# A change to a kernel

A Trainium2 kernel in raw Bass. Each change is traced through the code before it is run; then its result is given, and at the end why.

## The inputs

From the reference program:

~~~python
kernel_name = 'mk_perceiver_d4_seqx_r4_d57b8e'
~~~

The reference program's inputs, by name, type and shape:

~~~text
x: float32 [1, 128, 256]
ctx_1024: float32 [1, 12544, 256]
fside_SxS2_0: float32 [128, 12544]
fside_BxS2_0: float32 [1, 12544]
mask_BxS2_ik0: int32 [1, 12544]
mask_Bx1x1xS2_fk0: float32 [1, 1, 1, 12544]
L0_xattn_q_w: float32 [256, 256]
L0_xattn_q_b: float32 [256]
L0_xattn_k_w: float32 [256, 256]
L0_xattn_k_b: float32 [256]
L0_xattn_v_w: float32 [256, 256]
L0_xattn_v_b: float32 [256]
L0_attn_Wq: float32 [256, 256]
L0_attn_bq: float32 [256]
L0_attn_Wk: float32 [256, 256]
L0_attn_bk: float32 [256]
L0_attn_Wv: float32 [256, 256]
L0_attn_bv: float32 [256]
L0_ffn_Wg: float32 [256, 16]
L0_ffn_bg: float32 [16]
L0_ffn_w1: float32 [16, 256, 256]
L0_ffn_b1: float32 [16, 1]
L0_ffn_w2: float32 [16, 256, 256]
L0_ffn_b2: float32 [16, 1]
L0_ffn_w3: float32 [16, 256, 256]
L0_ffn_b3: float32 [16, 1]
L1_xattn_Wk: float32 [256, 256]
L1_xattn_bk: float32 [256]
L1_xattn_Wv: float32 [256, 256]
L1_xattn_bv: float32 [256]
L1_xattn_Wq: float32 [256, 256]
L1_xattn_bq: float32 [256]
L1_xattn_Wo: float32 [256, 256]
L1_xattn_bo: float32 [256]
L1_attn_Wq: float32 [256, 256]
L1_attn_Wk: float32 [256, 256]
L1_attn_Wv: float32 [256, 256]
L1_attn_Wb: float32 [256, 4]
L1_attn_conv_q_w: float32 [256, 4]
L1_attn_conv_k_w: float32 [256, 4]
L1_attn_conv_v_w: float32 [256, 4]
L1_attn_ms_w3: float32 [256, 3]
L1_attn_ms_w15: float32 [256, 15]
L1_attn_ms_w31: float32 [256, 31]
L1_attn_kernel_mix_w: float32 [192, 64]
L1_attn_channel_mixer_w: float32 [256, 256]
L1_attn_fusion_w1: float32 [268, 512]
L1_attn_fusion_b1: float32 [512]
L1_attn_fusion_w2: float32 [512, 12]
L1_attn_fusion_b2: float32 [12]
L1_attn_o_norm_w: float32 [64]
L1_attn_Wo: float32 [256, 256]
L1_ffn_gate_w: float32 [256, 8]
L1_ffn_w1: float32 [8, 256, 512]
L1_ffn_b1: float32 [8, 512]
L1_ffn_ln1_g: float32 [8, 512]
L1_ffn_ln1_b: float32 [8, 512]
L1_ffn_w2: float32 [8, 512, 256]
L1_ffn_b2: float32 [8, 256]
L1_ffn_ln_g: float32 [256]
L1_ffn_ln_b: float32 [256]
L2_xattn_wq: float32 [256, 256]
L2_xattn_bq: float32 [256]
L2_xattn_wk: float32 [256, 256]
L2_xattn_bk: float32 [256]
L2_xattn_wv: float32 [256, 256]
L2_xattn_bv: float32 [256]
L2_xattn_wo: float32 [256, 256]
L2_xattn_bo: float32 [256]
L2_attn_W: float32 [256, 768]
L2_ffn_w1: float32 [256, 1024]
L2_ffn_b1: float32 [1024]
L2_ffn_w2: float32 [1024, 256]
L2_ffn_b2: float32 [256]
L3_xattn_Wq: float32 [256, 256]
L3_xattn_bq: float32 [256]
L3_xattn_Wk: float32 [256, 256]
L3_xattn_bk: float32 [256]
L3_xattn_Wv: float32 [256, 256]
L3_xattn_bv: float32 [256]
L3_xattn_Wo: float32 [256, 256]
L3_xattn_bo: float32 [256]
L3_attn_ln_w: float32 [256]
L3_attn_ln_b: float32 [256]
L3_attn_w_qkv: float32 [768, 256]
L3_attn_w_out: float32 [256, 256]
L3_ffn_centroids: float32 [8, 256]
L3_ffn_ln_g: float32 [8, 256]
L3_ffn_ln_b: float32 [8, 256]
L3_ffn_w1: float32 [8, 1024, 256]
L3_ffn_b1: float32 [8, 1024]
L3_ffn_w2: float32 [8, 256, 1024]
L3_ffn_b2: float32 [8, 256]
~~~

## The kernel

This version passes the check below. Parts that the changes do not touch are left out, as marked.

~~~python
from contextlib import ExitStack
import numpy as np
import concourse.bass as bass
from concourse import mybir
F32 = mybir.dt.float32
I32 = mybir.dt.int32
F32R = mybir.dt.float32r
ALU = mybir.AluOpType
ACT = mybir.ActivationFunctionType
AX = mybir.AxisListType.X
P = 128
D = 256
# ... lines 13 to 15 left out
HD = D // HX
HPC = P // HD
# ... lines 18 to 25 left out
    def sem(self, name):
        if name not in self.sems:
            self.sems[name] = self.nc.alloc_semaphore(f"{self.name}_{name}")
        return self.sems[name]
# ... lines 30 to 65 left out
class BlockKeys(Module):
    SLOT = 2 * HD
    SLOTS = 3
    ROWS = SLOTS * SLOT
    PAIRS = P // SLOT
# ... lines 71 to 73 left out
    def lay_out(self, st):
        sb = self.sb
        self.held, self.first = Module(self.nc, self.name + "_early"), st["ctx"]
        self.wq, self.wv = sb("wq", [P, DC, D]), sb("wv", [P, DC, D])
        self.bias_k = sb("bias_k", [P, DC])
        self.bias_q, self.bias_scaled = sb("bias_q", [self.ROWS, HX // 2]), sb("bias_scaled", [self.ROWS, HX // 2])
# ... lines 80 to 88 left out
        w, sem = self.w, self.sem
# ... lines 90 to 92 left out
        w, sem = self.w, self.sem
# ... lines 94 to 98 left out
        at = bass.ds(b * KB, nk)
# ... lines 100 to 105 left out
    def prepare(self, e):
        sem, wk, ctx = self.sem, self.first[:, :, KB:KB + D], self.first[:, :, 0:KB]
# ... lines 108 to 110 left out
        e.tensor_tensor(self.wk_part[:, LOW], wk, self.wk_part[:, HIGH].bitcast(F32), ALU.subtract).then_inc(sem("k_weights_split"), 1)
# ... lines 112 to 115 left out
        e.tensor_tensor(self.ctx_part[:, 0, LOW], ctx, self.ctx_part[:, 0, HIGH].bitcast(F32), ALU.subtract).then_inc(sem("first_ctx_split"), 1)
# ... lines 117 to 119 left out
        e.tensor_tensor(self.wv_part[:, LOW], self.wv[:], self.wv_part[:, HIGH].bitcast(F32), ALU.subtract).then_inc(sem("v_weights_split"), 1)
        e.memset(self.v[:, :, :, :, HD:VW], 0.0).then_inc(sem("v_zero"), 1)
    def prepare_more(self, e):
        sem = self.sem
# ... lines 124 to 133 left out
        e.tensor_tensor(self.ctx_part[:, 1, LOW], self.ctx[:, 1], self.ctx_part[:, 1, HIGH].bitcast(F32), ALU.subtract).then_inc(sem("ctx_split"), 1)
# ... lines 135 to 139 left out
        sem = self.sem
# ... lines 141 to 148 left out
        sem = self.sem
# ... lines 150 to 158 left out
        sem = self.sem
# ... lines 160 to 163 left out
    def keys_low(self, e, part):
        sem = self.sem
        e.wait_ge(sem("k_high"), part + 1)
        e.scalar_tensor_tensor(self.kT[:, 0, LOW, part], self.banks[part][:], self.bias_k[:, part:part + 1],
                               self.kT[:, 0, HIGH, part].bitcast(F32), ALU.add, ALU.subtract).then_inc(sem("proj_copied"), 1)
    def values_out(self, e, n, bank):
        sem = self.sem
# ... lines 171 to 175 left out
    def stack_pair(self, e, odd, pair, nk, landed):
        for slot, (_, part) in enumerate(PRODUCTS):
            e.dma_start(self.k_stack[slot * self.SLOT:(slot + 1) * self.SLOT, odd, pair::self.PAIRS, 0:nk].bitcast(F32),
                        self.kT[pair * self.SLOT:(pair + 1) * self.SLOT, odd, part, :, 0:nk].bitcast(F32)
# ... lines 180 to 184 left out
def cross_attention(nc, st, m):
    w, sb, ps, sem = m.w, m.sb, m.ps, m.sem
# ... lines 187 to 194 left out
    SLOT, SLOTS, ROWS, PAIRS = m.SLOT, m.SLOTS, m.ROWS, m.PAIRS
    wq, bias_k, bias_q, wk_part, wv_part = m.wq, m.bias_k, m.bias_q, m.wk_part, m.wv_part
    ctx, ctx_part, kT, k_stack, v = m.ctx, m.ctx_part, m.kT, m.k_stack, m.v
    raw, pad, mask = m.raw, m.pad, m.mask
    q_full = sb("q_full", [ROWS, HX // 2, P])
    q_stack = sb("q_stack", [ROWS, HX, P], F32R)
    neg_max = sb("neg_max", [P, 2, HX])
    max_step = sb("max_step", [P, HX])
    alpha = sb("alpha", [P, HX])
    prob = sb("prob", [P, P_RING, KB])
    probT = sb("probT", [P, PT_RING, KB])
    oT = sb("oT", [P, 4, P])
    acc = sb("acc", [P, HX, VW])
    rsum = sb("rsum", [P, HX])
    o = sb("o", [P, D])
    o2T = sb("o2T", [P, DC, P])
    p_s = [ps(f"p_s{i}") for i in range(S_RING)]
    p_t = [ps(f"p_t{i}") for i in range(T_RING)]
    p_proj, p_oT = ps("p_proj"), ps("p_oT")
    STACKED = SLOTS * PAIRS * 16
    LAST = NBLK
    keys = lambda b: TAIL if isinstance(b, int) and b == LAST else KB
    def loads(b, odd):
        return b // 2 + 1 if isinstance(b, int) else (b - odd) // 2 + 1
    def in_register(eng, value):
        return value if isinstance(value, int) else eng.to_reg(value)
    def lagging(b, odd, step, lag):
        h = step - lag
        if h >= 0:
            return (b, odd, h) if h < HX else None
        return None if isinstance(b, int) and b == 0 or h < -HX else (b - 1, 1 - odd, h + HX)
    def over_blocks(eng, body, peeled=0):
        body(0, 0)
        body(1, 1)
        with eng.Fori(1, (NBLK - peeled) // 2) as pair:
            body(pair * 2, 0)
            body(pair * 2 + 1, 1)
        for b in range(NBLK - peeled, LAST + 1):
            body(b, b % 2)
    def copied(h):
        return "probT_copied_dve" if h % HX in DVE_COPIES else "probT_copied_act"
    def copies(b, h):
        mine = [i for i in range(HX) if copied(i) == copied(h)]
        return b * len(mine) + len([i for i in mine if i <= h]) if h >= 0 else \
            b * len(mine) - len([i for i in mine if i - HX > h])
    def copy_turned(e, copy, b, odd, h):
        nk = keys(b)
        e.wait_ge(sem("turned"), b * HX + h + 1)
        if not (isinstance(b, int) and b == 0 and h < PT_RING):
            e.wait_ge(sem("valued"), b * 4 + h // 4 - 1)
        copy(probT[:, h % PT_RING, 0:nk], p_t[h % T_RING][:, 0:nk]).then_inc(sem(copied(h)), 1)
    with nc.Block() as block:
        @block.gpsimd
        def _(e):
            clear_last(e, st["last"])
        @block.sync
        def _(e):
            ctx_dram = w["ctxT"].rearrange("(c p) n -> p c n", p=P)
            def load(b, odd):
                nk = keys(b)
                if not (isinstance(b, int) and b == 2):
                    e.wait_ge(sem("ctx_split"), b - 2)
                e.dma_start(ctx[:, odd, :, 0:nk], ctx_dram[:, :, bass.ds(b * KB, nk)]).then_inc(sem(f"ctx_loaded_{odd}"), 16)
                e.wait_ge(sem("mask_made"), b - 1)
                m.load_masks(e, b, odd, nk)
            def stack_k(b, odd):
                nk = keys(b)
                split, used = in_register(e, b * 4 + 2), in_register(e, (b - 1) * HX)
                e.wait_ge(sem("proj_copied"), split)
                if not (isinstance(b, int) and b < 2):
                    e.wait_ge(sem("scored"), used)
                for pair in range(PAIRS):
                    m.stack_pair(e, odd, pair, nk, f"k_stacked_{odd}")
            def body(b, odd):
                if not (isinstance(b, int) and b + 2 > LAST):
                    load(b + 2, odd)
                if not (isinstance(b, int) and b == LAST):
                    stack_k(b + 1, 1 - odd)
            e.dma_start(bias_v[:], w["bv"]).then_inc(sem("out_weights"), 16)
            e.dma_start(wo[:], w["wo"].rearrange("(c p) n -> p c n", p=P)).then_inc(sem("out_weights"), 16)
            e.dma_start(bias_o[:], w["bo"]).then_inc(sem("out_weights"), 16)
# ... lines 276 to 281 stand in the diff
                used = in_register(e, (b - 1) * 4)
                e.wait_ge(sem("v_ones"), 1)
                e.wait_ge(sem("projected"), used)
                high, low = ctx_part[:, odd, HIGH, :, 0:nk], ctx_part[:, odd, LOW, :, 0:nk]
                e.tensor_copy(high, ctx[:, odd, :, 0:nk]).then_inc(sem("ctx_high"), 1)
                e.wait_ge(sem("ctx_high"), b - 1)
                e.tensor_tensor(low, ctx[:, odd, :, 0:nk], high.bitcast(F32), ALU.subtract).then_inc(sem("ctx_split"), 1)
            def make_mask(b, odd):
                nk = keys(b)
                e.wait_ge(sem(f"mask_loaded_{odd}"), loads(b, odd) * 32)
                if not (isinstance(b, int) and b < 2):
                    used = in_register(e, (b - 1) * HX)
                    e.wait_ge(sem("v_ones"), 1)
                    e.wait_ge(sem("maxed"), used)
                e.tensor_tensor(mask[:, odd, 0:nk], raw[:, odd, 0:nk], pad[:, odd, 0:nk], ALU.add).then_inc(sem("mask_made"), 1)
# ... lines 297 to 304 stand in the diff
            over_blocks(e, body)
        @block.tensor
        def _(e):
            keep_busy(e, p_oT, ident, 9)
            e.wait_ge(sem("normed"), 1)
            for c in range(DC):
                i = e.transpose(p_t[0][:, c * P:(c + 1) * P], xn[:, c * P:(c + 1) * P], ident[:])
            i.then_inc(sem("xn_turned"), 1)
            def project(b, odd, part, half=None):
                nk = keys(b)
                halves = (0, 1) if half is None or part < 2 else (half,)
                if part == 0:
                    e.wait_ge(sem("ctx_split"), b)
                if 0 in halves:
                    e.wait_ge(sem("proj_copied"), b * 4 + part)
                if part == 2 and 0 in halves and not (isinstance(b, int) and b < 2):
                    e.wait_ge(sem("added"), b - 1)
                steps = [(a, c, c == 0 and a == PRODUCTS[0], c == DC - 1 and a == PRODUCTS[-1])
                         for a in PRODUCTS for c in range(DC)]
                if part < 2:
                    for (wp, cp), c, start, stop in steps:
                        i = e.matmul(p_proj[:, 0:nk], wk_part[:, wp, c, part * P:(part + 1) * P],
                                     ctx_part[:, odd, cp, c, 0:nk], start=start, stop=stop)
                if part >= 2:
                    i = None
                    for t in halves:
                        k0 = ((part - 2) * 2 + t) * P
                        if k0 < nk:
                            for (wp, cp), c, start, stop in steps:
                                i = e.matmul(p_proj[:, t * D:(t + 1) * D], ctx_part[:, odd, cp, c, k0:k0 + P],
                                             wv_part[:, wp, c, :], start=start, stop=stop)
                if 1 in halves:
                    if i is None:
                        e.nop().then_inc(sem("projected"), 1)
                    else:
                        i.then_inc(sem("projected"), 1)
            def scores(b, odd, h):
                nk = keys(b)
                if not (isinstance(b, int) and b == 0 and h < S_RING):
                    e.wait_ge(sem("exped"), b * HX + h - S_RING + 1)
                e.matmul(p_s[h % S_RING][:, 0:nk], q_stack[0:ROWS, h, :], k_stack[0:ROWS, odd, h // 2, 0:nk],
                         start=True, stop=True).then_inc(sem("scored"), 1)
            def turn(b, odd, h):
                nk = keys(b)
                e.wait_ge(sem("exped"), b * HX + h + 1)
                if not (isinstance(b, int) and b == 0 and h < T_RING):
                    e.wait_ge(sem(copied(h - T_RING)), copies(b, h - T_RING))
                for t in range(nk // P):
                    i = e.transpose(p_t[h % T_RING][:, t * P:(t + 1) * P], prob[:, h % P_RING, t * P:(t + 1) * P], ident[:])
                i.then_inc(sem("turned"), 1)
            def values(b, odd, g):
                nk = keys(b)
                if g == 0:
                    e.wait_ge(sem("proj_copied"), (b + 1) * 4)
                    if not (isinstance(b, int) and b == 0):
                        e.wait_ge(sem("oT_copied"), b)
                last_of = {copied(h): h for h in range(4 * g, 4 * g + 4)}
                for h in last_of.values():
                    e.wait_ge(sem(copied(h)), copies(b, h))
                for t in range(nk // P):
                    for s in range(4):
                        h = 4 * g + s
                        i = e.matmul(p_oT[VW * s:VW * s + VW, g * P:(g + 1) * P], v[:, odd, t, h, :],
                                     probT[:, h % PT_RING, t * P:(t + 1) * P], start=t == 0, stop=t == nk // P - 1)
                i.then_inc(sem("valued"), 1)
            def turn_out(b, projected):
                e.wait_ge(sem("oT_copied"), b + 1)
                e.wait_ge(sem("proj_copied"), projected)
                if not (isinstance(b, int) and b == 0):
                    e.wait_ge(sem("added"), b)
                for g in range(4):
                    i = e.transpose(p_proj[:, g * P:(g + 1) * P], oT[:, g, :], ident[:])
                i.then_inc(sem("o_turned"), 1)
            def behind(b, odd, step):
                at = lagging(b, odd, step, TURN_LAG)
                if at:
                    turn(*at)
                at = lagging(b, odd, step, VALUE_LAG)
                if at and at[2] % 4 == 0:
                    values(at[0], at[1], at[2] // 4)
                if step % HX == OUT_STEP:
                    at = lagging(b, odd, step, HX + OUT_STEP)
                    if at:
                        turn_out(at[0], 4 * NBLK + 4 if step > HX or isinstance(b, int) and b == LAST else 4 * b + 6)
            def body(b, odd):
                first, last = isinstance(b, int) and b == 0, isinstance(b, int) and b == LAST
# ... lines 391 to 397 stand in the diff
                        e.wait_ge(sem(f"k_stacked_{odd}"), (loads(b, odd) - (1 - odd)) * STACKED)
                    scores(b, odd, h)
                    behind(b, odd, h)
                    for part, half in (FIRST_PROJECT_STEPS if first else PROJECT_STEPS).get(h, ()) if not last else ():
                        project(b + 1, 1 - odd, part, half)
            def project_q(pairs):
                for pair in pairs:
                    for slot in range(SLOTS):
                        for c in range(DC):
                            i = e.matmul(p_t[pair // 4][slot * SLOT:(slot + 1) * SLOT, pair % 4 * P:(pair % 4 + 1) * P],
                                         wq[:, c, pair * SLOT:(pair + 1) * SLOT], xnT[:, c, :], start=c == 0, stop=c == DC - 1)
                i.then_inc(sem("q_made"), 1)
            keep_busy(e, p_oT, ident, 4)
            e.wait_ge(sem("q_weights"), 32)
            e.wait_ge(sem("xnT_copied"), 1)
            project_q(range(0, 4))
            project_q(range(4, 8))
            keep_busy(e, p_oT, ident, 8)
            over_blocks(e, body)
            for step in range(HX, HX + DRAIN):
                behind(LAST, LAST % 2, step)
            keep_busy(e, p_s[0], ident, 8)
            e.wait_ge(sem("o_final"), 1)
            for c in range(DC):
                i = e.transpose(p_t[0][:, c * P:(c + 1) * P], o[:, c * P:(c + 1) * P], ident[:])
            i.then_inc(sem("o2_turned"), 1)
            keep_busy(e, p_s[0], ident, 4)
            e.wait_ge(sem("o2T_copied"), 1)
            e.wait_ge(sem("out_weights"), 48)
            for c in range(DC):
                i = e.matmul(p_proj[:, 0:D], o2T[:, c, :], wo[:, c, :], start=c == 0, stop=c == DC - 1)
            i.then_inc(sem("out_made"), 1)
        @block.scalar
        def _(e):
            e.wait_ge(sem("stats"), 2)
            e.activation(rstd[:, 0:1], rstd[:, 1:2], ACT.Sqrt).then_inc(sem("root"), 1)
            def copy_proj(b, odd, part):
                nk = keys(b)
                e.wait_ge(sem("projected"), b * 4 + part + 1)
                if part < 2:
                    e.activation(kT[:, odd, HIGH, part, 0:nk], p_proj[:, 0:nk], ACT.Identity,
                                 bias=bias_k[:, part:part + 1]).then_inc(sem("k_high"), 1)
                    return
                else:
                    t0 = (part - 2) * 2
                    nt = min(2, max(nk // P - t0, 0))
                    if nt:
                        i = e.activation(v[:, odd, t0:t0 + nt, :, 0:HD],
                                         p_proj[:, 0:nt * D].rearrange("p (t h d) -> p t h d", t=nt, h=HX), ACT.Copy)
                    else:
                        i = e.nop()
                i.then_inc(sem("proj_copied"), 1)
            def body(b, odd):
                first, last = isinstance(b, int) and b == 0, isinstance(b, int) and b == LAST
                nk = keys(b)
                copy_steps = FIRST_COPY_STEPS if first else PROJ_COPY_STEPS
                for h in range(HX):
                    e.wait_ge(sem("maxed"), b * HX + h + 1)
                    if not (first and h < P_RING):
                        e.wait_ge(sem("turned"), b * HX + h - P_RING + 1)
                    e.activation(prob[:, h % P_RING, 0:nk], p_s[h % S_RING][:, 0:nk], ACT.Exp,
                                 bias=neg_max[:, odd, h:h + 1], scale=-1.0).then_inc(sem("exped"), 1)
                    if h in copy_steps and not last:
                        copy_proj(b + 1, 1 - odd, copy_steps.index(h))
                    behind(b, odd, h)
            def behind(b, odd, step):
                if step % HX == ALPHA_STEP:
                    at = lagging(b, odd, step, HX + ALPHA_STEP)
                    if at:
                        rise(at[0])
                at = lagging(b, odd, step, COPY_LAG)
                if at and at[2] not in DVE_COPIES:
                    copy_turned(e, e.copy, *at)
            def rise(b):
                e.wait_ge(sem("stepped"), b + 1)
                if not (isinstance(b, int) and b == 0):
                    e.wait_ge(sem("scaled"), b)
                e.activation(alpha[:], max_step[:], ACT.Exp).then_inc(sem("alpha"), 1)
            e.wait_ge(sem("q_bias_scaled"), 1)
            e.wait_ge(sem("q_made"), 2)
            for pair in range(4, 8):
                e.activation(q_full[:, pair, :], p_t[1][0:ROWS, pair % 4 * P:(pair % 4 + 1) * P], ACT.Identity,
                             bias=m.bias_scaled[:, pair:pair + 1], scale=float(HD) ** -0.5).then_inc(sem("q_copied_act"), 1)
            over_blocks(e, body)
            for step in range(HX, HX + DRAIN):
                behind(LAST, LAST % 2, step)
            next_root(e, st)
        @block.vector
        def _(e):
            e.bn_stats(stats[:], x[:]).then_inc(sem("bn"), 1)
            e.memset(neg_max[:], BIG).then_inc(sem("acc_zero"), 1)
            e.wait_ge(sem("bn"), 1)
            e.bn_aggr(mean_var[:], stats[:]).then_inc(sem("stats"), 1)
            e.wait_ge(sem("stats"), 1)
            e.tensor_scalar(rstd[:, 1:2], mean_var[:, 1:2], 1e-5, None, ALU.add).then_inc(sem("stats"), 1)
            e.wait_ge(sem("root"), 1)
            e.reciprocal(rstd[:, 1:2], rstd[:, 0:1]).then_inc(sem("bn"), 1)
            e.wait_ge(sem("bn"), 2)
            e.tensor_scalar(xn[:], x[:], mean_var[:, 0:1], rstd[:, 1:2], ALU.subtract, ALU.mult).then_inc(sem("normed"), 1)
            e.memset(acc[:], 0.0).then_inc(sem("acc_zero"), 1)
            def k_low(b, odd, part):
                nk = keys(b)
                e.wait_ge(sem("k_high"), b * 2 + part + 1)
                e.scalar_tensor_tensor(kT[:, odd, LOW, part, 0:nk], p_proj[:, 0:nk], bias_k[:, part:part + 1],
                                       kT[:, odd, HIGH, part, 0:nk].bitcast(F32), ALU.add,
                                       ALU.subtract).then_inc(sem("proj_copied"), 1)
            e.wait_ge(sem("xn_turned"), 1)
            e.tensor_copy(xnT[:].rearrange("p c n -> p (c n)"), p_t[0][:, 0:D]).then_inc(sem("xnT_copied"), 1)
            e.wait_ge(sem("q_weights"), 32)
            e.wait_ge(sem("q_made"), 1)
            for pair in range(4):
# ... lines 509 to 528 stand in the diff
                nk = keys(b)
                e.wait_ge(sem("mask_made"), b + 1)
                for h in range(HX):
                    made, raised = in_register(e, b * HX + h + 1), in_register(e, (b - 1) * HX + h + 1)
                    e.wait_ge(sem("acc_zero"), 2)
                    if not first:
                        e.wait_ge(sem("maxed"), raised)
                        if h == 0:
                            e.wait_ge(sem("stepped"), b)
                    e.wait_ge(sem("scored"), made)
# ... lines 539 to 548 stand in the diff
                    behind(b, odd, h)
                if not first:
                    e.wait_ge(sem("alpha"), b)
                e.wait_ge(sem("maxed"), (b + 1) * HX)
                e.tensor_tensor(max_step[:], neg_max[:, odd, :], neg_max[:, 1 - odd, :], ALU.subtract).then_inc(sem("stepped"), 1)
            def behind(b, odd, step):
                if step % HX == OT_COPY_STEP:
                    at = lagging(b, odd, step, HX + OT_COPY_STEP)
                    if at:
                        copy_oT(at[0])
                if step % HX == ADD_STEP:
                    at = lagging(b, odd, step, HX + ADD_STEP)
                    if at:
                        accumulate(at[0])
                at = lagging(b, odd, step, COPY_LAG)
                if at and at[2] in DVE_COPIES:
                    copy_turned(e, e.tensor_copy, *at)
            def copy_oT(b):
                e.wait_ge(sem("valued"), (b + 1) * 4)
                if not (isinstance(b, int) and b == 0):
                    e.wait_ge(sem("o_turned"), b)
                e.tensor_copy(oT[:].rearrange("p g n -> p (g n)"), p_oT[:]).then_inc(sem("oT_copied"), 1)
            def accumulate(b):
                e.wait_ge(sem("alpha"), b + 1)
                if not (isinstance(b, int) and b == 0):
                    e.wait_ge(sem("added"), b)
                a = acc[:, :, 0:HD + 1]
                e.tensor_tensor(a, a, alpha[:].unsqueeze(2).broadcast_to([P, HX, HD + 1]), ALU.mult).then_inc(sem("scaled"), 1)
                e.wait_ge(sem("scaled"), b + 1)
                e.wait_ge(sem("o_turned"), b + 1)
                e.tensor_tensor(a, a, p_proj[:].rearrange("p (h d) -> p h d", h=HX)[:, :, 0:HD + 1], ALU.add).then_inc(sem("added"), 1)
            over_blocks(e, body)
            for step in range(HX, HX + DRAIN):
                behind(LAST, LAST % 2, step)
            e.wait_ge(sem("added"), LAST + 1)
            e.reciprocal(rsum[:], acc[:, :, HD]).then_inc(sem("rsum"), 1)
            e.wait_ge(sem("rsum"), 1)
            e.tensor_tensor(o[:].rearrange("p (h d) -> p h d", h=HX), acc[:, :, 0:HD],
                            rsum[:].unsqueeze(2).broadcast_to([P, HX, HD]), ALU.mult).then_inc(sem("rsum"), 1)
            e.wait_ge(sem("rsum"), 2)
            e.wait_ge(sem("out_weights"), 48)
            e.tensor_tensor(o[:], o[:], bias_v[:], ALU.add).then_inc(sem("o_final"), 1)
            e.wait_ge(sem("o_final"), 1)
            e.wait_ge(sem("o2_turned"), 1)
            e.tensor_copy(o2T[:].rearrange("p c n -> p (c n)"), p_t[0][:, 0:D]).then_inc(sem("o2T_copied"), 1)
            e.tensor_tensor(x[:], x[:], bias_o[:], ALU.add).then_inc(sem("x_biased"), 1)
            e.wait_ge(sem("x_biased"), 1)
            e.wait_ge(sem("out_made"), 1)
            e.tensor_tensor(x[:], x[:], p_proj[:, 0:D], ALU.add)
    m.end(st["last"], clear_now=True)
NT = 7
KB2 = NT * P
HALF = KB2 // 2
NB = NKEYS // KB2
QUADS = 4
SLOTS = 8
WAVES = 16
LAG = 8
RING = 3
GROUP = 64
MROWS = 112
TOP, MASK = 3 * HD, 3 * HD + 2
HIGH, LOW = 0, 1
PRODUCTS = ((HIGH, HIGH), (HIGH, LOW), (LOW, HIGH))
FIRST_KEYS = (0, 2, 1, 3)
EARLY_QUADS = 2
class TurnedKeys(Module):
    def __init__(self, nc, name, w, mask_kind):
        super().__init__(nc, name)
        self.w, self.mask_kind = w, mask_kind
        self.mask_dram = nc.dram_tensor(f"{name}_mask_dram", [2, NKEYS], F32R, kind="Internal").ap() if mask_kind else None
    def lay_out(self):
        sb = self.sb
        self.wk_part, self.wv_part = (sb(n, [P, 2, DC, D], F32R) for n in ("wk_part", "wv_part"))
        self.bias_k, self.bias_q = sb("bias_k", [P, DC]), sb("bias_q", [1, D])
        self.ones, self.minus = sb("ones", [2, P]), sb("minus", [2, P], F32R)
        self.kT = sb("kT_even", [P, 2, DC, KB2], F32R)
        self.k_stack = sb("k_stack_even", [P, SLOTS, KB2], F32R)
        self.v = sb("v_even", [P, NT, HX, VW])
    def load_context(self, e, ctx):
        for half in range(2):
            keys = slice(half * HALF, (half + 1) * HALF)
            e.dma_start(ctx[:, :, keys], self.w["ctxT"].rearrange("(c p) n -> p c n", p=P)[:, :, keys]
                        ).then_inc(self.sem(f"ctx_0_loaded_{half}"), 16)
    def stack_minus(self, e, odd, k_stack):
        for r in range(2):
            at = GROUP * r + TOP
            e.dma_start(k_stack[at:at + 2].bitcast(F32).rearrange("o s (t n) -> o (s t) n", t=NT),
                        self.minus[:].bitcast(F32).unsqueeze(1).broadcast_to([2, SLOTS * NT, P])
                        ).then_inc(self.sem(f"minus_stacked_{odd}"), 16)
    def stack_mask(self, e, b, k_stack):
        for r in range(2):
            at = GROUP * r + MASK
            e.dma_start(k_stack[at:at + 2].bitcast(F32),
                        self.mask_dram[:, b * KB2:(b + 1) * KB2].bitcast(F32).unsqueeze(1).broadcast_to([2, SLOTS, KB2])
# ... lines 644 to 663 left out
    def make_mask(self, e, raw, mask, mask_part):
        sem = self.sem
# ... lines 666 to 673 left out
        e.tensor_tensor(mask_part[:, LOW], mask[:], mask_part[:, HIGH].bitcast(F32), ALU.subtract).then_inc(sem("mask_split"), 1)
    def split_values(self, e, wv):
        sem = self.sem
# ... lines 677 to 679 left out
        e.tensor_tensor(self.wv_part[:, LOW], wv, self.wv_part[:, HIGH].bitcast(F32), ALU.subtract).then_inc(sem("v_weights_split"), 1)
class EarlyKeys:
# ... lines 682 to 693 left out
        m, w, sem = self.m, self.m.w, self.m.sem
# ... lines 695 to 713 left out
        m, sem = self.m, self.m.sem
# ... lines 715 to 717 left out
    def split_weights(self, e):
        m, sem = self.m, self.m.sem
# ... lines 720 to 722 left out
        e.tensor_tensor(m.wk_part[:, LOW], self.wk[:], m.wk_part[:, HIGH].bitcast(F32), ALU.subtract).then_inc(sem("k_weights_split"), 1)
    def split_half(self, e, half):
        sem = self.m.sem
        keys = slice(half * HALF, (half + 1) * HALF)
# ... lines 727 to 730 left out
        e.tensor_tensor(self.ctx_part[:, LOW, :, keys], self.ctx[:, :, keys], self.ctx_part[:, HIGH, :, keys].bitcast(F32),
                        ALU.subtract).then_inc(sem("ctx_0_split"), 1)
    def part_and_keys(self, n):
        i = FIRST_KEYS[n]
        return i // 2, slice(i % 2 * HALF, (i % 2 + 1) * HALF)
# ... lines 736 to 738 left out
        m, sem = self.m, self.m.sem
# ... lines 740 to 748 left out
        m, sem, bank = self.m, self.m.sem, self.banks[n % 2]
# ... lines 750 to 755 left out
        for at, t in enumerate(self.tiles(n)):
# ... lines 757 to 761 left out
        m, sem = self.m, self.m.sem
# ... lines 763 to 767 left out
    def keys_low(self, e, n, bank):
        m, sem = self.m, self.m.sem
        part, keys = self.part_and_keys(n)
        e.wait_ge(sem("k_high"), n + 1)
        e.scalar_tensor_tensor(m.kT[:, LOW, part, keys], bank[:, 0:HALF], m.bias_k[:, part:part + 1],
                               m.kT[:, HIGH, part, keys].bitcast(F32), ALU.add, ALU.subtract).then_inc(sem("k_split"), 1)
    def values_out(self, e, n):
        m, sem, tt, bank = self.m, self.m.sem, self.tiles(n), self.banks[n % 2]
# ... lines 776 to 780 left out
        m, sem = self.m, self.m.sem
# ... lines 782 to 789 left out
def cross_attention_turned(nc, st, m, ready=False, following=None):
# ... lines 791 to 793 left out
    sb, ps, sem = m.sb, m.ps, m.sem
# ... lines 795 to 808 left out
    nat = sb("nat", [P, SLOTS, P])
    q_max = sb("q_max", [P, SLOTS, P], F32R)
    q_sub = sb("q_sub", [P, SLOTS, P], F32R)
    kT = (m.kT, sb("kT_odd", [P, 2, DC, KB2], F32R))
    k_stack = (m.k_stack, sb("k_stack_odd", [P, SLOTS, KB2], F32R))
# ... lines 814 to 833 left out
    ITEMS, PAIRS = 8, 4
# ... lines 835 to 861 left out
    rows_of = lambda r: slice(GROUP * r, GROUP * r + rows_used)
    tiles_of = lambda half: range(0, 4) if half == 0 else range(4, NT)
    v_tiles = lambda i: [t for t in (2 * (i - 4), 2 * (i - 4) + 1) if t < NT]
    half_rows = lambda r: slice(GROUP * r, GROUP * r + GROUP)
    with nc.Block() as block:
# ... lines 867 to 924 left out
        def _(e):
# ... lines 926 to 941 left out
            def split_ctx(b):
# ... lines 943 to 949 left out
                for c in range(DC):
                    for half in range(2):
                        keys = slice(half * HALF, (half + 1) * HALF)
                        e.tensor_copy(ctx_part[:, odd, HIGH, c, keys], ctx[:, c, keys]).then_inc(sem("ctx_high"), 1)
                e.wait_ge(sem("ctx_high"), 2 * DC * b)
                e.tensor_tensor(ctx_part[:, odd, LOW], ctx[:], ctx_part[:, odd, HIGH].bitcast(F32),
                                ALU.subtract).then_inc(sem("ctx_split"), 1)
# ... lines 957 to 959 left out
            def take_step(b):
# ... lines 961 to 963 left out
                e.tensor_tensor(step[:], tops[:, b % 2, :, 2], top[:, b % 2], ALU.subtract).then_inc(sem("stepped"), 1)
# ... lines 965 to 976 left out
            heads = nat[:].rearrange("q s (r e) -> q (s r) e", r=2)
            e.tensor_copy(heads[:, :, HD:2 * HD].bitcast(F32R), heads[:, :, 0:HD]).then_inc(sem("nat_filled"), 1)
# ... lines 979 to 987 left out
        def _(e):
# ... lines 989 to 1003 left out
            def pair_products(b, i, r, bank):
# ... lines 1005 to 1008 left out
                if i < 2:
                    keys = slice(bank * HALF, (bank + 1) * HALF)
# ... lines 1011 to 1015 left out
            def project_round(b, i, turn, third):
                x, y = pair_products(b, i, turn, 0), pair_products(b, i, 1 - turn, 1)
                if turn == 0:
                    first, last = (0, 2 * len(x) // 3) if third == 0 else (2 * len(x) // 3, len(x))
                else:
                    first, last = (0, len(x) // 3) if third == 0 else (len(x) // 3, len(x))
                if turn == 0 and first == 0:
# ... lines 1023 to 1031 left out
                for k in range(first, last):
# ... lines 1033 to 1060 left out
            def scores(u):
                b, half = u // WAVES, u % 4 // 2
                if u % 4 == 0:
                    e.wait_ge(sem("q_copied"), u // 4 + 1)
                if u % 4 == 3 and turned_at(u // 4 + 1) is not None:
                    e.wait_ge(sem("q_copied"), u // 4 + 2)
# ... lines 1067 to 1136 left out
            for s in range(SLOTS):
# ... lines 1138 to 1195 left out
        def _(e):
# ... lines 1197 to 1219 left out
            def copy_turned_and_valued(group):
# ... lines 1221 to 1223 left out
                if old is None:
                    e.copy(q_sub[:, q % 4, :], bank[:, 0:P]).then_inc(sem("q_copied"), 1)
                    e.copy(q_sub[:, 4 + q % 4, :], bank[:, P:2 * P]).then_inc(sem("s_free"), 1)
                elif q is not None:
                    e.copy(q_sub[:, q % 4::4, :], bank[:, 0:2 * P].rearrange("p (s n) -> p s n", s=2)).then_inc(sem("q_copied"), 1)
# ... lines 1229 to 1240 left out
            if not ready:
                e.wait_ge(sem("k_weights"), 16)
                e.copy(wk_part[:, HIGH], wk).then_inc(sem("k_weights_high"), 1)
                for half in range(2):
                    keys = slice(half * HALF, (half + 1) * HALF)
# ... lines 1246 to 1269 left out
        def _(e):
            def k_low(b, i, bank):
                part, keys = i // 2, slice(i % 2 * HALF, (i % 2 + 1) * HALF)
                e.wait_ge(sem("k_high"), 4 * b + (FIRST_KEYS[i] if b == 0 else i) + 1)
                e.scalar_tensor_tensor(kT[b % 2][:, LOW, part, keys], bank[:, 0:HALF], bias_k[:, part:part + 1],
                                       kT[b % 2][:, HIGH, part, keys].bitcast(F32), ALU.add, ALU.subtract).then_inc(sem("k_split"), 1)
# ... lines 1276 to 1283 left out
            e.tensor_scalar(xn[:], x[:], mean_var[:, 0:1], rstd[:, 1:2], ALU.subtract, ALU.mult).then_inc(sem("normed"), 1)
            e.wait_ge(sem("xn_turned"), 1)
            e.tensor_copy(xnT[:].rearrange("p c n -> p (c n)"), s_bank[0][:, 0:D]).then_inc(sem("xnT_copied"), 1)
            if not ready:
                e.wait_ge(sem("k_weights_high"), 1)
                e.tensor_tensor(wk_part[:, LOW], wk, wk_part[:, HIGH].bitcast(F32), ALU.subtract).then_inc(sem("k_weights_split"), 1)
                for half in range(2):
                    keys = slice(half * HALF, (half + 1) * HALF)
                    e.wait_ge(sem("ctx_0_high"), half + 1)
                    e.tensor_tensor(ctx_part[:, 0, LOW, :, keys], ctx[:, :, keys], ctx_part[:, 0, HIGH, :, keys].bitcast(F32),
                                    ALU.subtract).then_inc(sem("ctx_0_split"), 1)
# ... lines 1295 to 1299 left out
            heads = nat[:].rearrange("q s (r e) -> q (s r) e", r=2)
            made = s_bank[1][:, 0:D].rearrange("q (h d) -> q h d", h=HX)
            e.tensor_scalar(heads[:, :, 0:HD].bitcast(F32R), made, float(HD) ** -0.5, None, ALU.mult).then_inc(sem("nat_filled"), 1)
            e.wait_ge(sem("nat_filled"), 1)
            e.scalar_tensor_tensor(heads[:, :, 2 * HD:3 * HD].bitcast(F32R), made, float(HD) ** -0.5, heads[:, :, 0:HD],
                                   ALU.mult, ALU.subtract).then_inc(sem("nat_filled"), 1)
# ... lines 1306 to 1334 left out
            def split_top(q):
# ... lines 1336 to 1344 left out
                e.tensor_tensor(columns(q, LOW).bitcast(F32R), t, columns(q, HIGH), ALU.subtract).then_inc(sem("raised"), 1)
# ... lines 1346 to 1405 left out
def norm_vector(e, m, link, tag, scratch, src, out, eps=1e-5):
# ... lines 1407 to 1412 left out
    e.tensor_scalar(out, src, mean_var[:, 0:1], rstd[:, 1:2], ALU.subtract, ALU.mult).then_inc(m.sem(f"{tag}_normed"), 1)
# ... lines 1414 to 1433 left out
def one_head_attention(nc, st, name, w, kind, early=None, load_next=None):
    m = Module(nc, name)
    sb, ps, sem = m.sb, m.ps, m.sem
# ... lines 1437 to 1453 left out
    with nc.Block() as block:
# ... lines 1455 to 1472 left out
        def _(e):
# ... lines 1474 to 1482 left out
            e.wait_ge(sem("q_copied"), 1)
# ... lines 1484 to 1519 left out
        def _(e):
# ... lines 1521 to 1530 left out
            i.then_inc(sem("q_copied"), 1)
# ... lines 1532 to 1568 left out
def token_choice_experts(nc, st, m, early):
    w, sb, ps, sem = m.w, m.sb, m.ps, m.sem
# ... lines 1571 to 1585 left out
    with nc.Block() as block:
# ... lines 1587 to 1650 left out
        def _(e):
# ... lines 1652 to 1660 left out
            def first(x_):
# ... lines 1662 to 1673 left out
            first(0)
            early.values_out(e, 1, p_h2[1])
            for x_ in range(E):
                if x_ + 1 < E:
                    first(x_ + 1)
# ... lines 1679 to 1724 left out
def top_two_experts(nc, st, m):
    w = m.w
    sb, ps, sem = m.sb, m.ps, m.sem
# ... lines 1728 to 1748 left out
    with nc.Block() as block:
# ... lines 1750 to 1825 left out
        def _(e):
# ... lines 1827 to 1862 left out
            for x_ in range(E):
                e.tensor_scalar(h[:, x_], h[:, x_], mean_var[:, x_, 0:1], rstd[:, 1, x_:x_ + 1],
                                ALU.subtract, ALU.mult).then_inc(sem("h_normed"), 1)
# ... lines 1866 to 1886 left out
def delta_rule_attention(nc, st, name, w, load_next):
    m = Module(nc, name)
    sb, ps, sem = m.sb, m.ps, m.sem
# ... lines 1890 to 1892 left out
    LAST = LEVELS - 1
# ... lines 1894 to 1945 left out
    def half(h):
        return slice(HW * (h % 2), HW * (h % 2) + HW), h // 2
    with nc.Block() as block:
# ... lines 1949 to 1968 left out
        def _(e):
            def spread(first, last):
                for k in range(first, last):
# ... lines 1972 to 2184 left out
        def _(e):
# ... lines 2186 to 2191 left out
            def short_taps(i, first, last):
                nonlocal short_done
                for j in range(first, last):
# ... lines 2195 to 2248 left out
            e.tensor_tensor(XT[:], ident[:].unsqueeze(1).broadcast_to([P, NH, P]), BT[:, 0], ALU.subtract).then_inc(sem("first_XT"), 1)
# ... lines 2250 to 2253 left out
            def convolve(first, last):
                nonlocal ms_done
                e.wait_ge(sem("vpad_made"), 1)
                for k in range(first, last):
# ... lines 2258 to 2268 left out
            for level in range(1, LEVELS):
# ... lines 2270 to 2295 left out
                if level < LAST:
                    e.wait_ge(sem("XBX_made"), level)
                    e.tensor_tensor(flat(X), flat(X), bank[1][:], ALU.subtract).then_inc(sem("X_updated"), 1)
                e.wait_ge(sem("XBXT_made"), level)
                e.tensor_tensor(flat(XT), flat(XT), bank[0][:], ALU.subtract).then_inc(sem("XT_updated"), 1)
# ... lines 2301 to 2323 left out
            e.tensor_tensor(lg[:], lg[:], mx[:].unsqueeze(2).broadcast_to([P, NH, 3]), ALU.subtract).then_inc(sem("lg_shifted"), 1)
# ... lines 2325 to 2349 left out
def rounded_ffn(nc, st, name, w, early):
    m = Module(nc, name)
    sb, ps, sem = m.sb, m.ps, m.sem
# ... lines 2353 to 2368 left out
    with nc.Block() as block:
# ... lines 2370 to 2393 left out
        def _(e):
# ... lines 2395 to 2400 left out
            for pair in range(4):
# ... lines 2402 to 2405 left out
                for n in range(2):
                    f = slice((2 * pair + n) * P, (2 * pair + n + 1) * P)
# ... lines 2408 to 2455 left out
        def _(e):
# ... lines 2457 to 2462 left out
            for half in range(2):
# ... lines 2464 to 2466 left out
                link(e.tensor_scalar(hh, hh, MAGIC, MAGIC, ALU.add, ALU.subtract))
                link(e.tensor_scalar(cc, hh, -4.0 * STEP, 4.0 * STEP, ALU.max, ALU.min))
                link(e.tensor_scalar(pc, cc, 4.0 / STEP, -63.0 / 128, ALU.mult, ALU.add))
                e.tensor_scalar(pc, pc, MAGIC, MAGIC, ALU.add, ALU.subtract).then_inc(sem("pieces"), 1)
                e.tensor_scalar(ab, hh, 4.0 * STEP, 0.0, ALU.subtract, ALU.max).then_inc(sem("above"), 1)
# ... lines 2472 to 2474 left out
                link(e.tensor_tensor(y1, y1, y0, ALU.subtract))
# ... lines 2476 to 2480 left out
                e.tensor_scalar(hT[:, half * 4:half * 4 + 4].rearrange("p c n -> p (c n)"), y0, MAGIC, MAGIC,
                                ALU.add, ALU.subtract).then_inc(sem("h_done"), 1)
            e.wait_ge(sem("out_made"), 1)
            link(e.tensor_scalar(out[:], p_o[:, 0:D], MAGIC, MAGIC, ALU.add, ALU.subtract))
            e.scalar_tensor_tensor(x[:], out[:], 1.0 / STEP, x[:], ALU.mult, ALU.add)
    m.end(st["last"])
def window_attention(nc, st, name, w, load_next):
    m = Module(nc, name)
    sb, ps, sem = m.sb, m.ps, m.sem
# ... lines 2490 to 2509 left out
    with nc.Block() as block:
# ... lines 2511 to 2519 left out
        def _(e):
# ... lines 2521 to 2531 left out
            for h in range(NH):
                r = slice(HW * (h % 2), HW * (h % 2) + HW)
# ... lines 2534 to 2618 left out
def nearest_expert(nc, st, m):
    w = m.w
    sb, ps, sem = m.sb, m.ps, m.sem
# ... lines 2622 to 2631 left out
    wanted, left, one = sb("wanted", [P, 8]), sb("left", [P, 2 * E]), sb("one", [P, E])
# ... lines 2633 to 2638 left out
    with nc.Block() as block:
# ... lines 2640 to 2648 left out
        def _(e):
# ... lines 2650 to 2660 left out
            def first(x_):
# ... lines 2662 to 2673 left out
            for n in range(E + 1):
                if n < E:
                    first(n)
# ... lines 2677 to 2766 left out
def build(nc, a, modules=None):
    m = Module(nc, "net")
    st = {n: m.sb(n, shape) for n, shape in (("x", [P, D]), ("ident", [P, P]), ("stack_rows", [P, 2]), ("warm", [P, 1]),
                                              ("ctx", [P, DC, KB2]))}
    with nc.Block() as block:
        @block.sync
        def _(e):
            e.dma_start(st["x"][:], a["x"]).then_inc(m.sem("loaded"), 16)
            e.dma_start(st["ident"][:], a["c_ident"]).then_inc(m.sem("loaded"), 16)
            e.dma_start(st["stack_rows"][:], a["c_stack_rows"]).then_inc(m.sem("loaded"), 16)
# ... lines 2777 to 2786 left out
        cross_attention_turned(nc, st, m, following=early)
# ... lines 2788 to 2804 left out
        cross_attention_turned(nc, st, m, following=following)
# ... lines 2806 to 2810 left out
        cross_attention_turned(nc, st, following, ready=True)
# ... lines 2812 to 2816 left out
        w.update(mixer=a["L1_attn_channel_mixer_w"], fw1=a["L1_attn_fusion_w1"], fb1=a["L1_attn_fusion_b1"],
                 fw2=a["L1_attn_fusion_w2"], fb2=a["L1_attn_fusion_b2"], onorm=a["L1_attn_o_norm_w"],
                 below=a["c_below"], causalT=a["c_upper"])
# ... lines 2820 to 2919 left out
~~~

## The check

Each version is built for the chip and then run in the instruction-level simulator with its race detector on. The run must end, and the outputs must be finite and agree with the reference within bounds. A version can fail by a data race, a semaphore race, a deadlock, NaN or inf, wrong values, a read of memory that it has not written, or a refusal by the build. The simulator fills memory that was never written with NaN and refuses most reads of bytes that still belong to an earlier tile. The race detector takes semaphore waits and drains, with what follows from them, as order. Queue order serves between TensorE's matmuls and transposes, except in the row-tile case below; on another engine it does not order a compute instruction's write after an earlier compute instruction's read, whatever the distance. It also counts as data races, when nothing orders them, two engines on one PSUM bank and 32-partition quadrant, reads included; two matmuls from different row tiles of one tiling mode into one bank and quadrant; and two Pool instructions in which different Q7 cores both read or both write the same 16 partitions, the cores being counted from each operand's start partition. A wait on an engine's compute instruction covers its earlier compute instructions. Most reads of SBUF or PSUM bytes last written under another tensor's name are refused, padding included.

## Change 1, to the kernel above

~~~diff
--- before.py
+++ after.py
@@ -276,6 +276,22 @@
             over_blocks(e, body, peeled=2)
         @block.gpsimd
         def _(e):
+            heads, last_slot = q_stack[:].rearrange("p (a j) n -> p a j n", j=2), slice((SLOTS - 1) * SLOT, ROWS)
+            e.wait_ge(sem("q_stacked"), 2)
+            e.wait_ge(sem("q_copied_act"), 4)
+            for j in range(2):
+                e.tensor_scalar(heads[:, 4:8, j, :], q_full[:, 4:8], st["stack_rows"][0:ROWS, j:j + 1], None,
+                                ALU.mult).then_inc(sem("q_high_pool"), 1)
+            for j in range(2):
+                e.wait_ge(sem("q_high_pool"), 2)
+                if j == 1:
+                    e.wait_ge(sem("q_stacked_pool"), 1)
+                e.tensor_scalar(q_full[last_slot, 0:4], q_full[last_slot, 4:8], st["stack_rows"][last_slot, j:j + 1], None,
+                                ALU.mult).then_inc(sem("q_masked"), 1)
+                e.wait_ge(sem("q_masked"), j + 1)
+                e.tensor_tensor(heads[last_slot, 4:8, j, :], q_full[last_slot, 0:4], heads[last_slot, 4:8, j, :].bitcast(F32),
+                                ALU.subtract).then_inc(sem("q_stacked_pool"), 1)
+            e.wait_ge(sem("q_stacked_pool"), 2)
             def split_ctx(b, odd):
                 nk = keys(b)
                 e.wait_ge(sem(f"ctx_loaded_{odd}"), loads(b, odd) * 16)
@@ -297,8 +313,6 @@
             def body(b, odd):
                 first, last = isinstance(b, int) and b == 0, isinstance(b, int) and b == LAST
                 if not first and not last:
-                    if isinstance(b, int) and b == 1:
-                        e.wait_ge(sem("q_stacked"), 4)
                     split_ctx(b + 1, 1 - odd)
                 if not first:
                     make_mask(b, odd)
@@ -391,7 +405,7 @@
                 for h in range(HX):
                     if first:
                         if h % HPC == 0:
-                            e.wait_ge(sem("q_stacked"), 2 * (h // HPC) + 2)
+                            e.wait_ge(sem("q_stacked" if h == 0 else "q_stacked_pool"), 2)
                         if h % 2 == 0 and h < HPC:
                             e.wait_ge(sem(f"first_k_stacked_{h // 2}"), SLOTS * 16)
                     elif h == 0:
@@ -509,20 +523,18 @@
                 e.tensor_scalar(q_full[:, pair, :], p_t[0][0:ROWS, pair * P:(pair + 1) * P],
                                 bias_q[:, pair:pair + 1], float(HD) ** -0.5, ALU.add, ALU.mult).then_inc(sem("q_copied"), 1)
             heads, last_slot = q_stack[:].rearrange("p (a j) n -> p a j n", j=2), slice((SLOTS - 1) * SLOT, ROWS)
-            def stack_high(g, j):
-                e.wait_ge(sem("q_copied" if g == 0 else "q_copied_act"), 4)
-                mine = slice(4 * g, 4 * g + 4)
-                e.tensor_scalar(heads[:, mine, j, :], q_full[:, mine], st["stack_rows"][0:ROWS, j:j + 1], None,
+            def stack_high(j):
+                e.wait_ge(sem("q_copied"), 4)
+                e.tensor_scalar(heads[:, 0:4, j, :], q_full[:, 0:4], st["stack_rows"][0:ROWS, j:j + 1], None,
                                 ALU.mult).then_inc(sem("q_high"), 1)
-            def stack_low(g, j):
-                e.wait_ge(sem("q_high"), 2 * g + j + 1)
-                mine = slice(4 * g, 4 * g + 4)
-                e.scalar_tensor_tensor(heads[last_slot, mine, j, :], q_full[last_slot, mine], st["stack_rows"][last_slot, j:j + 1],
-                                       heads[last_slot, mine, j, :].bitcast(F32), ALU.mult, ALU.subtract).then_inc(sem("q_stacked"), 1)
+            def stack_low(j):
+                e.wait_ge(sem("q_high"), j + 1)
+                e.scalar_tensor_tensor(heads[last_slot, 0:4, j, :], q_full[last_slot, 0:4], st["stack_rows"][last_slot, j:j + 1],
+                                       heads[last_slot, 0:4, j, :].bitcast(F32), ALU.mult, ALU.subtract).then_inc(sem("q_stacked"), 1)
             for j in range(2):
-                stack_high(0, j)
+                stack_high(j)
             for j in range(2):
-                stack_low(0, j)
+                stack_low(j)
             e.wait_ge(sem("acc_zero"), 2)
             def body(b, odd):
                 first, last = isinstance(b, int) and b == 0, isinstance(b, int) and b == LAST
@@ -539,10 +551,6 @@
                     s = p_s[h % S_RING][:, 0:nk]
                     e.tensor_tensor_reduce(s, s, mask[:, odd, 0:nk], -1.0, neg_max[:, 1 - odd, h:h + 1], ALU.add, ALU.min,
                                            neg_max[:, odd, h:h + 1]).then_inc(sem("maxed"), 1)
-                    if first and h in (1, 2):
-                        stack_high(1, h - 1)
-                    if first and h in (2, 3):
-                        stack_low(1, h - 2)
                     low_steps = FIRST_LOW_STEPS if first else K_LOW_STEPS
                     if h in low_steps and not last:
                         k_low(b + 1, 1 - odd, low_steps.index(h))
~~~

### Trace

1. The diff, hunk by hunk.
- Hunk 1 (Pool, before `split_ctx`): waits on `q_stacked` 2 and `q_copied_act` 4. Two `tensor_scalar` write `heads[:, 4:8, j, :]`, then per `j` a `tensor_scalar` into `q_full[last_slot, 0:4]` and a `tensor_tensor` into `heads[last_slot, 4:8, j, :]`. New semaphores: `q_high_pool`, `q_masked`, `q_stacked_pool`.
- Hunk 2 (Pool `body`): drops `e.wait_ge(sem("q_stacked"), 4)` at `b == 1`.
- Hunk 3 (TensorE `body`): at `h` 0 waits `q_stacked` 2, at the other multiple of `HPC` waits `q_stacked_pool` 2.
- Hunk 4 (Vector): `stack_high(j)` and `stack_low(j)` now serve only slots 0:4.
- Hunk 5 (Vector loop): drops `stack_high(1, ..)` and `stack_low(1, ..)` at `h` 1 to 3.

2. Sizes. `p_oT[VW * s:VW * s + VW, ...]` with four `s`, four groups `g` and `HPC = P // HD` fit HX 16, HD 16, HPC 8. Then SLOT is 32, SLOTS 3 (the local name, from `m`), ROWS 96, `last_slot` is 64:96. `heads` is [96, 8, 2, 128]; `heads[:, 4:8, j, :]` and `q_full[:, 4:8]` are both [96, 4, 128], with a [96, 1] scalar. The last-slot operands are [32, 4, 128] with a [32, 1] scalar. Head index is 2a + j, so a 4..7 gives heads 8..15. The shapes agree.

3. Legality on Pool. All operands are SBUF: `q_full`, `q_stack`, `stack_rows`. The Trainium skill (GPSIMD reference) bars PSUM, and none is touched. The combined multiply-and-subtract is split into `tensor_scalar` and `tensor_tensor`; the F32R output has the same form as the Pool's `e.tensor_tensor(low, ..., high.bitcast(F32), ALU.subtract)` in `split_ctx`. All operands of an instruction start together, at 0 or at 64. Whether the builder takes `tensor_scalar` with a pointer scalar on Pool is not printed, but nothing shown forbids it.

4. Who writes what the first two Pool instructions read? `q_full[:, 4:8]` comes from ScalarE, `for pair in range(4, 8)`, four increments of `q_copied_act`. The wait for 4 is the full total. `stack_rows` is loaded in the `net` block and was already read on Vector by the stacking code. The outputs `heads[:, 4:8]` are written by nobody else now, since Vector's group 1 is gone.

5. Is the scratch use of `q_full[last_slot, 0:4]` safe? Vector wrote it (`q_copied`, four increments) and reads it in `stack_high(0)`, `stack_high(1)`, `stack_low(0)`, `stack_low(1)`. Only the two `stack_low` increment `q_stacked`, so value 2 means both finished, and a wait on an engine's compute instruction covers its earlier compute instructions, the `stack_high` reads included. No later Vector line reads `q_full`. The overwrite is ordered after every old read by `e.wait_ge(sem("q_stacked"), 2)`.

6. Pool by hand.
- `j` 0 and 1 of the first loop: `q_high_pool` reaches 2.
- Second loop, `j` 0: wait 2; mask written, `q_masked` 1; wait 1; subtract, `q_stacked_pool` 1.
- `j` 1: wait `q_high_pool` 2 again (already met), wait `q_stacked_pool` 1, which holds the scratch rewrite until the previous subtract has read it; mask, `q_masked` 2; wait 2; subtract, `q_stacked_pool` 2.
- Final wait 2.
Each read-after-write and write-after-read on the scratch has a wait between. Each wait equals a count that only Pool's own earlier increments can form, so no wait can be met by a different set of increments.

7. Do the Q7 cores clash? Counted from the start partition, the first pair, starting at 0, uses core 4 for 64..79; the last-slot instructions, starting at 64, use core 0 for the same partitions of `q_full`, `heads` and `stack_rows`. The skill's warning in the GPSIMD reference is that consecutive Pool instructions are no barrier between cores. Here `e.wait_ge(sem("q_high_pool"), 2)` stands between, covering both starters. The two full-height instructions share their core mapping, and their outputs differ in `j`. Going the other way, from start 64 back to start 0 in `split_ctx`, `e.wait_ge(sem("q_stacked_pool"), 2)` closes the gap.

8. TensorE. At `h` 0 it needs heads 0..7: Vector's `stack_low` for both `j`, total 2, waited as 2. At `h` 8 it waits `q_stacked_pool` 2, after both low parts of heads 8..15 are in place. The high rows 0:64 of those heads were finished before, through `q_high_pool`. While TensorE reads heads 0..7, Pool writes 8..15: disjoint bytes. `h % HPC == 0` hits only 0 and 8, so the two names cover all trips.

9. Does removing `q_stacked` 4 on Pool expose anything? At `b` 1, `split_ctx(2, 0)` waits `ctx_loaded_0` at 2 * 16 = 32 and `projected` 4, then writes `ctx_part[:, 0]`; `project(1, 1, ...)` reads half 1. `ctx_high` is incremented by Pool and waited at 1. `make_mask(1, 1)` writes `mask[:, 1]`, while Vector in block 0 reads `mask[:, 0]`. Neither touches what Vector did at heads 1 to 3. The old wait carried no data that these accesses need.

10. Does Vector lose an order with its dropped wait on `q_copied_act`? ScalarE reads `p_t[1]` for that copy. Vector's `copy_turned` reads `p_t` only after `turned`; TensorE's `turn` waits `exped`, and ScalarE's first `exped` follows its four `q_full` activations, which a wait covers. So the bank stays ordered both for TensorE's write and Vector's read. In the same way the `p_t[0]` reads on Vector precede `maxed`, hence `exped`, hence the first `turn`.

11. Could it deadlock? Pool waits on Vector's opening (`xn_turned`, `q_weights`, `q_made` 1) and ScalarE's opening (`q_bias_scaled`, `q_made` 2). TensorE issues both `project_q` before its first `q_stacked` wait. Vector's first trip needs `mask_made` 1; Pool's `body(0, 0)` makes no mask before or after the change, so that count comes from elsewhere and does not wait for the new prologue. TensorE at `h` 8 waits for Pool, which by then needs only those openings. No cycle is formed.

12. Values. The product of `q_full` with the 0/1-style row mask, less the rounded high part, is the same expression as the old `ALU.mult, ALU.subtract`, with one fp32 store between. The high part is read back through `bitcast(F32)` after being stored, so low remains the residue. Rows whose mask is zero give zero less zero. The three semaphore names come from `sem()`; how many the module already holds is left out, and three more is small against the 256 on the core, of which some are reserved.

13. Weighing. The riskiest access is the Pool's rewrite of `q_full[last_slot, 0:4]`, with its change of core mapping at partition 64; it is closed by `q_stacked` 2, `q_high_pool` 2 and `q_stacked_pool` 1. No fault survives the printed lines. What remains is the builder's acceptance of the Pool `tensor_scalar`. The forecast is that the version passes.

Verdict before the run: it passes the check (chance of passing: 87 in 100).

### Result

The version passed the check.

## Why change 1 passed

A near version failed with a data race:

~~~text
RaceCondition: Serialization hazard (Pool instruction with Q7 core 4 reading SBUF partitions 64-79 then Pool instruction with Q7 core 0 reading SBUF partitions 64-79): the earlier instruction is Pool instruction #143 and engine Pool is only synchronized with Pool instructions through #142 when the current instruction issues; two Q7 cores both reading, or both writing, the same 16 SBUF partitions at the same time can corrupt data and hang the Pool engine (seen on trn2 hardware). Make the Pool engine wait for the earlier instruction's completion before it issues the current one.
Earlier instruction:
[cut]
~~~

From that version to this one:

~~~diff
--- before.py
+++ after.py
@@ -284,5 +284,7 @@
                                 ALU.mult).then_inc(sem("q_high_pool"), 1)
             for j in range(2):
-                e.wait_ge(sem("q_high_pool"), j + 1)
+                e.wait_ge(sem("q_high_pool"), 2)
+                if j == 1:
+                    e.wait_ge(sem("q_stacked_pool"), 1)
                 e.tensor_scalar(q_full[last_slot, 0:4], q_full[last_slot, 4:8], st["stack_rows"][last_slot, j:j + 1], None,
                                 ALU.mult).then_inc(sem("q_masked"), 1)
@@ -290,4 +292,5 @@
                 e.tensor_tensor(heads[last_slot, 4:8, j, :], q_full[last_slot, 0:4], heads[last_slot, 4:8, j, :].bitcast(F32),
                                 ALU.subtract).then_inc(sem("q_stacked_pool"), 1)
+            e.wait_ge(sem("q_stacked_pool"), 2)
             def split_ctx(b, odd):
                 nk = keys(b)
~~~

The riskiest place is where the Pool prologue moves from operands starting at partition 0 to operands starting at 64. Both full-height `tensor_scalar` instructions read `q_full[:, 4:8]` from start 0, so core 4 serves partitions 64-79. The next one reads `q_full[last_slot, 4:8]` from start 64, so core 0 serves the same partitions. `e.wait_ge(sem("q_high_pool"), 2)` holds it until both have finished.

The near version waited for `j + 1`, which is 1 on the first trip. Only the first full-height instruction was then finished, which fits the message: earlier instruction #143, synchronized through #142. Likely #142 and #143 are the two full-height instructions. The rule, that two cores must not both read the same 16 partitions at once, comes from the check and the message.

Two other waits were added, and neither alone was run. `q_stacked_pool` 1 at `j == 1` orders the rewrite of the scratch `q_full[last_slot, 0:4]` after the subtract that reads it. The closing `q_stacked_pool` 2 orders the last-slot work before `split_ctx` and later Pool instructions.

Across engines, `q_stacked` 2 puts Vector's reads of `q_full` before the scratch writes, and `q_stacked_pool` 2 puts heads 8 to 15 before TensorE's reads.

On a chip. No chip run of this version is shown, and a pass in the simulator leaves that open.

The trace in hindsight. The forecast was right. Step 7 decided it: it set core 4 against core 0 on partitions 64 to 79 and named the wait for 2 covering both starters, the pair the near version's message reports. Step 6 closed the scratch reuse with `q_stacked_pool` 1.



Step 2's sizes are inferred, since the lines that set `HX` and `VW` are left out. Step 11 assumes that `mask_made` 1 comes from elsewhere, and step 12 guesses a 0/1 row mask; their lines are not printed. The pass settles step 3's doubt whether the build takes a Pool `tensor_scalar` with a pointer scalar.

To carry over. When work moves to Pool and consecutive instructions start at different partitions, check that the wait or explicit drain between them covers every earlier Pool instruction that would, with the later one, both read or both write the same 16 partitions through different cores, not just the one whose data is needed.
